# A change to a kernel

A Trainium2 kernel in raw Bass. Each change is traced through the code before it is run; then its result is given, and at the end why.

## The inputs

From the reference program:

~~~python
kernel_name = 'mk_vit_tower_d2_tok_img1024_r4_0c822b'
~~~

The reference program's inputs, by name, type and shape:

~~~text
x: float32 [32, 3, 96, 96]
L0_tok_W: float32 [768, 256]
L0_tok_b: float32 [256]
L0_tok_cls_token: float32 [1, 1, 256]
L0_tok_pos_embedding: float32 [1, 37, 256]
L0_tok_gamma: float32 [256]
L0_tok_beta: float32 [256]
L0_attn_time_maa_x: float32 [1, 1, 256]
L0_attn_time_maa_w: float32 [1, 1, 256]
L0_attn_time_maa_k: float32 [1, 1, 256]
L0_attn_time_maa_v: float32 [1, 1, 256]
L0_attn_time_maa_r: float32 [1, 1, 256]
L0_attn_time_maa_w1: float32 [256, 128]
L0_attn_time_maa_w2: float32 [4, 32, 256]
L0_attn_time_decay: float32 [1, 1, 256]
L0_attn_time_decay_w1: float32 [256, 64]
L0_attn_time_decay_w2: float32 [64, 256]
L0_attn_time_faaaa: float32 [16, 16]
L0_attn_W_r: float32 [256, 256]
L0_attn_W_k: float32 [256, 256]
L0_attn_W_v: float32 [256, 256]
L0_attn_W_o: float32 [256, 256]
L0_attn_ln_g: float32 [256]
L0_attn_ln_b: float32 [256]
L0_ffn_router_w: float32 [8, 256]
L0_ffn_w1: float32 [8, 1024, 256]
L0_ffn_w2: float32 [8, 256, 1024]
L0_ffn_expert_scale: float32 [8]
L1_attn_Wq: float32 [256, 512]
L1_attn_Wkv: float32 [256, 1024]
L1_attn_Wout: float32 [512, 256]
L1_attn_lambda_q1: float32 [32]
L1_attn_lambda_k1: float32 [32]
L1_attn_lambda_q2: float32 [32]
L1_attn_lambda_k2: float32 [32]
L1_attn_gamma: float32 [64]
L1_ffn_router_weight: float32 [32, 256]
L1_ffn_e_score_bias: float32 [32]
L1_ffn_gate_up_proj: float32 [32, 256, 256]
L1_ffn_down_proj: float32 [32, 256, 128]
L1_ffn_shared_gate_w: float32 [256, 256]
L1_ffn_shared_up_w: float32 [256, 256]
L1_ffn_shared_down_w: float32 [256, 256]
~~~

## The kernel

This version passes the check below. Parts that the changes do not touch are left out, as marked.

~~~python
import concourse.bass as bass
from concourse import mybir
from contextlib import ExitStack
F32 = mybir.dt.float32
F32R = mybir.dt.float32r
BF16 = mybir.dt.bfloat16
ALU = mybir.AluOpType
ACT = mybir.ActivationFunctionType
AX = mybir.AxisListType
P = 128
IMAGES, SEQ, C = 32, 37, 256
PATCHES = SEQ - 1
TOK = IMAGES * SEQ
KH = C // P
CH_IMAGES = 8
CH = CH_IMAGES * SEQ
CHUNKS = IMAGES // CH_IMAGES
STREAMS = CHUNKS
# ... lines 19 to 22 left out
GT = 74
TILES = TOK // GT
EROWS = 34
# ... lines 26 to 28 left out
HEADS, HD = 8, 32
LAMBDA_INIT = 0.8 - 0.6 * 2.718281828459045 ** -0.3
PAIRS = IMAGES // 2
CHUNK_PAIRS = CH_IMAGES // 2
QP = 64
# ... lines 34 to 39 left out
class Norm:
    def __init__(self, sem, name):
# ... lines 42 to 44 left out
        self.spread, self.normed = sem(f"{name}_spread"), sem(f"{name}_normed")
# ... lines 46 to 49 left out
        self.top, self.take = sb("top", [GT, TILES, 8]), sb("take", [GT, TILES, 8])
# ... lines 51 to 54 left out
    def __init__(self, eng, sem, it=0, per=0):
        self.eng, self.sem, self.base, self.n, self.per = eng, sem, it * per, 0, per
# ... lines 57 to 69 left out
        last = pe.matmul(c.stat[s], c.mean_w[:, :], halves[k], start=(k == 0), stop=(k == KH - 1))
# ... lines 71 to 82 left out
def norm_centre_dve(dve, c, nm, s, n, src):
    dve.wait_ge(nm.mean_ready, n)
    dve.tensor_tensor(c.xc[s][:, :, :], src, over_halves(c.stat[s]), ALU.subtract).then_inc(nm.centred, 1)
# ... lines 86 to 97 left out
def norm_scale_dve(dve, c, nm, s, n, out):
    dve.wait_ge(nm.spread, n)
    dve.tensor_tensor(out, c.xc[s][:, :, :], over_halves(c.stat[s]), ALU.mult).then_inc(nm.normed, 1)
def staggered(stages):
    for t in range(STREAMS + max(lag for lag, stage in stages)):
        for lag, stage in sorted(stages, key=lambda x: -x[0]):
            if 0 <= t - lag < STREAMS:
                stage(t - lag)
def in_turn(stages):
    for lag, stage in stages:
        for s in range(STREAMS):
            stage(s)
# ... lines 110 to 113 left out
def norm_stages_act(act, c, nm, lag):
    return [(lag, lambda s: norm_square_act(act, c, nm, s, s + 1)),
            (lag + 1, lambda s: norm_std_act(act, c, nm, s, s + 1))]
# ... lines 117 to 120 left out
def setup_stream_buffers(ctx, nc, c, tag, area=None):
    sb = lambda name, shape, dt=F32: ctx.enter_context(nc.sbuf_tensor(f"{tag}_{name}", shape, dt))
    if area is None:
        c.xc, c.sq, c.xn = ([sb(f"{name}{s}", [P, KH, CH]) for s in range(STREAMS)] for name in ("xc", "sq", "xn"))
    else:
        c.xc, c.sq, c.xn = ([area[:, (i * STREAMS + s) * KH * CH:(i * STREAMS + s + 1) * KH * CH]
                             .rearrange("p (k n) -> p k n", k=KH) for s in range(STREAMS)] for i in range(3))
    c.std = [sb(f"std{s}", [GT, CH // GT]) for s in range(STREAMS)]
    c.diag = [sb(f"diag{s}", [GT, CH // GT, GT]) for s in range(STREAMS)]
    c.ps = [ctx.enter_context(nc.psum_tensor(f"{tag}_ps{s}", [P, 2, 512], F32)) for s in range(STREAMS)]
    c.stat = [c.ps[s][:, 0, 0:CH] for s in range(STREAMS)]
    c.var = [c.ps[s][0:GT, 0, CH:CH + CH // GT] for s in range(STREAMS)]
def phase_tokens(nc, c):
    with ExitStack() as ctx:
        sb = lambda name, shape, dt=F32: ctx.enter_context(nc.sbuf_tensor(name, shape, dt))
# ... lines 136 to 141 left out
        xn = c.xn
# ... lines 143 to 156 left out
        sem = c.sem
# ... lines 158 to 173 left out
        with nc.Block() as block:
            @block.sync
            def _(sp):
                sp.dma_start(wtok[:, :, :], d["wtok"]).then_inc(first_loaded, 16)
                sp.dma_start(patches[0], d["patches"][0]).then_inc(x_loaded[0], 16)
                for dst, src in ((c.vec[:, :], d["vec"]), (pos[:, :, :], d["pos"]),
                                 (c.mean_w[:, :], d["mean_w"]), (c.ident_c[:, :], d["ident_c"])):
                    sp.dma_start(dst, src).then_inc(norm_loaded, 16)
                for s in S2[1:]:
                    sp.dma_start(patches[s], d["patches"][s]).then_inc(x_loaded[s], 16)
                for dst, src in ((w_lora[:, :, :], d["w_lora"]),
                                 (w_lora2[:, :], d["w_lora2"]), (w_rkv[:, :, :, :], d["w_rkv"]),
                                 (w_decay[:, :, :], d["w_decay"]), (w_decay2[:, :], d["w_decay2"]),
                                 (head_ones[:, :], d["head_ones"])):
                    sp.dma_start(dst, src).then_inc(consts_loaded, 16)
                sp.dma_start(pick_id[:, :], d["pick_id"]).then_inc(pick_loaded, 16)
                sp.dma_start(c.w_o[:, :, :], d["w_o"]).then_inc(c.late_loaded, 16)
                sp.dma_start(c.router0[:, :, :], d["router0"]).then_inc(c.late_loaded, 16)
                sp.dma_start(c.escale[:, :], d["escale"].partition_broadcast(GT)).then_inc(c.late_loaded, 16)
                sp.dma_start(c.red[:, :, :], d["red"]).then_inc(c.scan_tables_loaded, 16)
                load_first_units_sp(sp, c, d["moe0"])
            CONSTS, NORM_CONSTS = 6 * 16, 4 * 16
            @block.tensor
            def _(pe):
# ... lines 198 to 264 left out
            def _(dve):
                dve.memset(c.eps[:, :], LN_EPS).then_inc(start_ready, 1)
                dve.wait_ge(norm_loaded, NORM_CONSTS)
                for k in range(KH):
                    dve.tensor_scalar(pos[:, k, 1:SEQ], pos[:, k, 1:SEQ], c.vcol("tok_b", k), None, ALU.add).then_inc(pos_ready, 1)
                    dve.tensor_scalar(pos[:, k, 0:1], pos[:, k, 0:1], c.vcol("cls", k), None, ALU.add).then_inc(pos_ready, 1)
                dve.wait_ge(pos_ready, 2 * KH)
                n = [s + 1 for s in S2]
                at = [slice(s * CH, (s + 1) * CH) for s in S2]
# ... lines 274 to 283 left out
                def residual(s):
                    norm_scale_dve(dve, c, n0, s, n[s], xn[s][:, :, :])
                    dve.wait_ge(n0.normed, n[s])
# ... lines 287 to 293 left out
                def mix_input(s):
                    norm_scale_dve(dve, c, n1, s, n[s], xn[s][:, :, :])
                    dve.wait_ge(n1.normed, n[s])
# ... lines 297 to 331 left out
            def _(act):
# ... lines 333 to 335 left out
                at = [slice(s * CH, (s + 1) * CH) for s in S2]
                def tanh_mix(s):
                    act.wait_ge(lora_ready, n[s])
                    act.activation(tanh_m[s][:, :], c.ps[s][:, 0, 0:CH], ACT.Tanh).then_inc(tanh_ready, 1)
                in_turn(norm_stages_act(act, c, n0, 1) + norm_stages_act(act, c, n1, 4) + [(7, tanh_mix)])
                for s in S2:
                    act.wait_ge(decay1_ready, n[s])
                    act.activation(tanh_d[s][:, :], c.ps[s][0:64, 0, 0:CH], ACT.Tanh).then_inc(decay_tanh, 1)
# ... lines 344 to 348 left out
                for s in S2:
                    act.wait_ge(evacuated, s + 1)
                    act.activation(c.w[:, :, at[s]], c.sq[s][:, :, :], ACT.Exp, scale=-1.0).then_inc(decay_done, 1)
                for f, dst in ((1, c.k), (2, None), (3, c.r)):
                    for s in S2:
                        act.wait_ge(proj_ready, f * STREAMS + s + 1)
                        out = vf[s][:, :, :] if dst is None else dst[:, :, at[s]]
                        if f == 2:
                            act.activation(c.hi[:, :, at[s]], c.ps[s][:, :, 0:CH], ACT.Copy).then_inc(v_hi_done, 1)
                        act.activation(out, c.ps[s][:, :, 0:CH], ACT.Copy).then_inc(evacuated, 1)
            @block.gpsimd
            def _(pool):
                at = [slice(s * CH, (s + 1) * CH) for s in S2]
                pool.wait_ge(pick_loaded, 16)
                pool.tensor_copy(c.pick[:, :, :], pick_id[:, :].unsqueeze(2).to_broadcast([3 * EROWS, EROWS, P])).then_inc(pick_ready, 1)
                for f in range(4):
                    for s in S2:
                        pool.wait_ge(mix_applied, f * STREAMS + s + 1)
                        if f == 0:
                            pool.wait_ge(lora_ready, s + 1)
                        elif f == 1:
                            pool.wait_ge(decay1_ready, s + 1)
                        else:
                            pool.wait_ge(proj_ready, (f - 1) * STREAMS + s + 1)
                        pool.tensor_tensor(xf[s][:, :, :], mixed[s][:, :, :], xn[s][:, :, :], ALU.add).then_inc(xf_ready, 1)
                for s in S2:
                    pool.wait_ge(evacuated, 2 * STREAMS + s + 1)
                    pool.wait_ge(v_hi_done, s + 1)
                    pool.tensor_tensor(c.lo[:, :, at[s]], vf[s][:, :, :],
                                       c.hi[:, :, at[s]].bitcast(F32), ALU.subtract).then_inc(v_lo_done, 1)
def phase_scan(nc, c):
    SPAN = 2 * CH
# ... lines 381 to 383 left out
    with ExitStack() as ctx:
        sb = lambda name, shape, dt=F32: ctx.enter_context(nc.sbuf_tensor(name, shape, dt))
        sem = c.sem
# ... lines 387 to 391 left out
        py = ctx.enter_context(nc.psum_tensor("py", [P, 2, 512], F32))
# ... lines 393 to 403 left out
        with nc.Block() as block:
            @block.tensor
            def _(pe):
                pe.wait_ge(sel_ready, 16)
                pe.wait_ge(c.scan_tables_loaded, 16)
                def repeat_v(i, j):
# ... lines 410 to 412 left out
                    for q in range(2):
                        for a, part in enumerate((c.hi, c.lo)):
                            at = i * SPAN + q * CH
# ... lines 416 to 443 left out
            def _(dve):
# ... lines 445 to 447 left out
                dve.memset(c.w[:, :, :].rearrange("p k (b t) -> p (k b) t", t=SEQ)[:, :, 0:1], 0.0).then_inc(w_zeroed, 1)
# ... lines 449 to 456 left out
                def take_y(i):
                    dve.wait_ge(summed, i * HS + (HS + SLOTS))
                    dve.tensor_tensor(by_bank(span(c.y, i)), py[:, :, 0:CH], by_bank(span(c.y, i)), ALU.add).then_inc(y_done, 1)
                def body(i, first, last):
                    for j in range(HS):
# ... lines 462 to 467 left out
                        dve.tensor_tensor_scan(state[j % SLOTS][:, :], span(c.w, i), kv[j % SLOTS][:, :], 0.0,
                                               op0=ALU.mult, op1=ALU.add).then_inc(scanned, 1)
# ... lines 470 to 476 left out
            def _(pool):
                pool.dma_start(sel[:, :, :], c.dram["sel"]).then_inc(sel_ready, 16)
                for b in range(SLOTS):
                    pool.memset(rs[b][:, :], 0.0).then_inc(rs_ready, 1)
                pool.wait_ge(rs_ready, SLOTS)
                with pool.Fori(0, HALVES) as i:
                    for j in range(HS):
                        pool.wait_ge(scanned, i * HS + j + 1)
                        wait_alone(c, pool, summed, i * HS + j + 1)
                        im = lambda t: t[:, :].rearrange("p (b t) -> p b t", t=SEQ)
                        rv = flat(c.r)[:, bass.ds(i * SPAN, SPAN)].rearrange("p (b t) -> p b t", t=SEQ)
                        pool.tensor_tensor(im(rs[j % SLOTS])[:, :, 1:SEQ], im(state[j % SLOTS])[:, :, 0:SEQ - 1], rv[:, :, 1:SEQ],
                                           ALU.mult).then_inc(rs_ready, 1)
def gate_weights_dve(dve, act_sems, c, r, experts, top, logits):
    exp_in, exp_out = act_sems
    E, T = experts, TILES
    link = Link(dve, r.step)
    two = top == 2
    ex = lambda ap: ap.unsqueeze(2).to_broadcast([GT, T, E])
    link(dve.tensor_reduce(r.m[:, :], logits, AX.X, ALU.max))
    dve.tensor_tensor(r.a[:, :, 0:E], logits, ex(r.m[:, :]), ALU.subtract).then_inc(exp_in, 1)
# ... lines 498 to 508 left out
        last = dve.max(r.top[:, t, :], chosen_from[:, t, 0:E])
# ... lines 510 to 512 left out
        last = dve.match_replace(r.rest[:, t, 0:E + 8], r.take[:, t, :], chosen_from[:, t, 0:E + 8], PICKED)
    link(last)
    link(dve.tensor_scalar(r.picked[:, :, 0:E], r.rest[:, :, 0:E], PICKED, None, ALU.is_equal))
    if two:
        dve.tensor_tensor(r.a[:, :, 0:E], r.p[:, :, 0:E], ex(r.top[:, :, 0]), ALU.subtract).then_inc(exp_in, 1)
# ... lines 518 to 521 left out
    link(dve.tensor_reduce(r.m[:, :], r.a[:, :, 0:E], AX.X, ALU.add))
# ... lines 523 to 525 left out
    link(dve.tensor_tensor(r.a[:, :, 0:E], r.a[:, :, 0:E], ex(r.m[:, :]), ALU.mult))
    if two:
        link(dve.tensor_tensor(r.a[:, :, 0:E], r.a[:, :, 0:E],
                               c.escale[:, :].unsqueeze(1).to_broadcast([GT, T, E]), ALU.mult))
    part = lambda i: r.parts[:, :, i * EROWS:i * EROWS + E]
    link(dve.tensor_copy(part(0), r.a[:, :, 0:E]))
# ... lines 532 to 538 stand in the diff
        sb = lambda name, shape, dt=F32: ctx.enter_context(nc.sbuf_tensor(f"{tag}_{name}", shape, dt))
        sem = lambda name: c.sem(f"{tag}_{name}")
        setup_stream_buffers(ctx, nc, c, tag)
        xn = c.xn
        if rwkv_out:
# ... lines 544 to 553 left out
        def over_rms(eng, s, signal):
            pairs = slice(s * CHUNK_PAIRS, (s + 1) * CHUNK_PAIRS)
# ... lines 556 to 559 left out
        hi_done, lo_done = sem("hi_done"), sem("lo_done")
# ... lines 561 to 563 left out
        router = c.router0 if top == 2 else c.router1
        exps = 2 if top == 2 else 1
        NX_LAG = 4 if rwkv_out else 3
        HT = TILES // 2
        turned_rows = [c.ps[1 + half][0:3 * EROWS, 1, :].bitcast(BF16)[:, 0:HT * GT] for half in range(2)]
        with nc.Block() as block:
# ... lines 570 to 575 stand in the diff
                pe.wait_ge(c.late_loaded, c.late_count[tag] * 16)
                n = [s + 1 for s in S2]
                at = [slice(s * CH, (s + 1) * CH) for s in S2]
                def y_of(s):
                    return [c.y[:, k, at[s]] for k in range(KH)]
                def turn_o(half, s):
                    if half:
# ... lines 583 to 585 left out
                    for m in range(2):
                        block = 2 * half + m
                        for p in range(CHUNK_PAIRS):
                            last = pe.matmul(c.ps[s][:, m, p * GT:(p + 1) * GT],
                                             c.o_tok[:, s * CHUNK_PAIRS + p, block * P:(block + 1) * P],
                                             c.ident_f[:, :], start=True, stop=True)
                    last.then_inc(oT_out if half == 0 else oT2_out, 1)
                def project(s, weights, source, blocks):
# ... lines 594 to 607 left out
                def logits(s):
                    pe.wait_ge(nx.normed, n[s])
# ... lines 610 to 626 left out
            def _(dve):
# ... lines 628 to 636 left out
                at = [slice(s * CH, (s + 1) * CH) for s in S2]
                def y_of(s):
                    return c.y[:, :, at[s]]
                def affine(s):
                    norm_scale_dve(dve, c, ny, s, n[s], xn[s][:, :, :])
                    dve.wait_ge(ny.normed, n[s])
# ... lines 643 to 646 left out
                def add(s):
                    dve.wait_ge(wo_mm, n[s])
                    hv = c.h[:, :, at[s]]
                    dve.tensor_tensor(hv, c.ps[s][:, :, 0:CH], hv, ALU.add).then_inc(h_added, 1)
# ... lines 651 to 656 left out
                else:
                    dve.wait_ge(rms_done, 1)
                    dve.tensor_scalar(c.o_ms[:, :, :], c.o_ms[:, :, :], 1e-8, None, ALU.add).then_inc(rms_steps, 1)
# ... lines 660 to 672 left out
            def _(act):
                n = [s + 1 for s in S2]
                def copy_turned(half, s):
                    act.wait_ge(oT_out if half == 0 else oT2_out, n[s])
                    act.activation(oT[s][:, 2 * half:2 * half + 2, :], c.ps[s][:, :, 0:CH],
                                   ACT.Copy).then_inc(oT_done if half == 0 else oT2_done, 1)
                if rwkv_out:
                    in_turn(norm_stages_act(act, c, ny, 0))
                    mixing = []
                else:
                    act.activation(c.o_ms[:, :, :], c.o_ms[:, :, :], ACT.Sqrt, scale=1.0 / 64).then_inc(rms_done, 1)
                    mixing = [(0, lambda s: copy_turned(0, s)), (1, lambda s: copy_turned(1, s))]
                staggered(mixing + norm_stages_act(act, c, nx, NX_LAG))
                for i in range(exps):
                    act.wait_ge(exp_in, i + 1)
                    act.activation(r.e[:, :, 0:E], r.a[:, :, 0:E], ACT.Exp).then_inc(exp_out, 1)
                for half in range(2):
                    act.wait_ge(turned, (half + 1) * HT)
                    act.activation(c.gates[:, half * HT * GT:(half + 1) * HT * GT], turned_rows[half], ACT.Copy).then_inc(rows_done, 1)
                act.wait_ge(rows_done, 2)
            @block.gpsimd
            def _(pool):
                n = [s + 1 for s in S2]
                at = [slice(s * CH, (s + 1) * CH) for s in S2]
                if not rwkv_out:
                    pool.wait_ge(rms_steps, 2)
                    over_rms(pool, S2[-1], o_normed_pool)
                for s in S2:
                    pool.wait_ge(nx.normed, n[s])
                    pool.tensor_copy(c.hi[:, :, at[s]], xn[s][:, :, :]).then_inc(hi_done, 1)
                    pool.wait_ge(hi_done, n[s])
                    pool.tensor_tensor(c.lo[:, :, at[s]], xn[s][:, :, :],
                                       c.hi[:, :, at[s]].bitcast(F32), ALU.subtract).then_inc(lo_done, 1)
def load_first_units_sp(sp, c, weights):
# ... lines 707 to 713 stand in the diff
    with ExitStack() as ctx:
        sb = lambda name, shape, dt=F32: ctx.enter_context(nc.sbuf_tensor(f"{tag}_{name}", shape, dt))
        sem = lambda name: c.sem(f"{tag}_{name}")
        raw, pick = c.raw, c.pick
# ... lines 718 to 727 left out
        hi_done, split_done = sem("w_hi"), sem("w_split")
# ... lines 729 to 736 left out
        def whole(eng, body):
# ... lines 738 to 740 left out
            for i in range(LOOPS * 2, units):
                body(i, i % 2, i // 2, i + 1 < units)
        def chunk_of(b, ch):
            return slice(E_AT[ch], E_AT[ch + 1]), E_AT[ch + 1] - E_AT[ch], (b * E_CHUNKS + ch) % 2
        up_at = lambda t, k, j: t[:, (k * UP + j) * P:(k * UP + j + 1) * P]
        down_at = lambda t, j, m: t[:, KH * UP * P + j * C + m * P:KH * UP * P + j * C + (m + 1) * P]
        with nc.Block() as block:
            @block.sync
            def _(sp):
                if after:
                    after(sp)
                with sp.Fori(0, (units - 2) // 2) as it:
                    for b in range(2):
                        sp.wait_ge(split_done, it * 2 + b + 1)
                        sp.dma_start(raw[b][:, 0:WIDTH], weights[it * 2 + b + 2]).then_inc(loaded[b], 16)
# ... lines 756 to 761 stand in the diff
                        sp.wait_ge(added, (units - 1) * E_CHUNKS + ch + 2)
                        sp.dma_start(c.dram["out"][:, :, at].rearrange("k p n -> p k n"), c.h[:, :, at]).then_inc(c.stored, 16)
                    sp.wait_ge(c.stored, 16 * E_CHUNKS)
            @block.gpsimd
            def _(pool):
                def split(i, b):
                    pool.tensor_copy(whi[b][:, :], raw[b][:, 0:WIDTH]).then_inc(hi_done, 1)
                    pool.wait_ge(hi_done, i)
                    pool.tensor_tensor(wlo[b][:, :], raw[b][:, 0:WIDTH], whi[b][:, :].bitcast(F32), ALU.subtract).then_inc(split_done, 1)
                pool.wait_ge(first_split, 2)
                pool.sem_inc(split_done, 1)
                split(1, 1)
                with pool.Fori(0, (units - 2) // 2) as it:
                    for b in range(2):
                        pool.wait_ge(down_out, (it * 2 + b + 1) * E_CHUNKS)
                        wait_alone(c, pool, loaded[b], (it + 1) * 16)
                        split(it * 2 + b + 2, b)
                if units % 2:
# ... lines 780 to 785 stand in the diff
                    v = i * E_CHUNKS + ch
                    at, w, q = chunk_of(b, ch)
                    for j in range(UP):
                        if gated and j % 2:
                            pe.wait_ge(multiplied, v * 2 + j // 2 + 1)
                        else:
                            pe.wait_ge(act_done, v * acts + (j // 2 if gated else j) + 1)
                        n = 0
                        for wt, xt in ((whi, c.hi), (wlo, c.hi), (whi, c.lo)):
                            for k in range(KH):
                                last = pe.matmul(pu[j][:, 0:w], up_at(wt[b], k, j), xt[:, k, at], start=(n == 0), stop=(n == 5))
                                n += 1
                        last.then_inc(up_out, 1)
                    for a in range(EXP):
                        g = a if gated else q
                        pe.wait_ge(weighted, v + (2 if gated else 1))
                        row = pair * 4 + 2 * b + a if gated else pair
                        last = pe.matmul(pg[g][:, 0:w], pick[:, row, :] if isinstance(row, int) else pick[:, bass.ds(row, 1), :].rearrange("r o p -> r (o p)"),
                                         c.gates[:, at], start=True, stop=True)
                    last.then_inc(gate_out, 1)
                def go_down(i, b, ch):
                    at, w, q = chunk_of(b, ch)
# ... lines 808 to 821 left out
                def body(i, b, pair, more):
                    for ch in range(E_CHUNKS):
                        if ch + 1 < E_CHUNKS:
                            go_up(i, b, pair, ch + 1)
                        elif more:
                            pe.wait_ge(split_done, i + 2)
# ... lines 828 to 831 left out
            def _(act):
                act.wait_ge(c.first_loaded, first_count)
                for part in (UP_PART, DOWN_PART):
                    act.activation(whi[0][:, part], raw[0][:, part], ACT.Copy).then_inc(first_hi, 1)
                def body(i, b, pair, more):
                    for ch in range(E_CHUNKS):
                        v = i * E_CHUNKS + ch
                        at, w, q = chunk_of(b, ch)
                        o = act_out[q]
                        act.wait_ge(weighted, v + 1)
                        for j in range(acts):
                            bank = 2 * j if gated else j
                            act.wait_ge(up_out, v * UP + bank + 1)
                            act.activation(o[:, j, 0:w], pu[bank][:, 0:w], ACT.Silu).then_inc(act_done, 1)
                        act.wait_ge(weighted, v + 1 + 2)
                        act.activation(hhi[q][:, :, 0:w], hid[q][:, :, 0:w], ACT.Copy).then_inc(hi_ready, 1)
                whole(act, body)
            @block.vector
            def _(dve):
                for i, part in enumerate((UP_PART, DOWN_PART)):
                    dve.wait_ge(first_hi, i + 1)
                    dve.tensor_tensor(wlo[0][:, part], raw[0][:, part], whi[0][:, part].bitcast(F32),
                                      ALU.subtract).then_inc(first_split, 1)
# ... lines 855 to 859 left out
                def weigh(i, b, ch):
                    v = i * E_CHUNKS + ch
                    at, w, q = chunk_of(b, ch)
# ... lines 863 to 879 left out
                    dve.tensor_tensor(hlo[q][:, :, 0:w], hid[q][:, :, 0:w], hhi[q][:, :, 0:w].bitcast(F32), ALU.subtract).then_inc(hid_split, 1)
                def add(i, b, ch):
                    at, w, q = chunk_of(b, ch)
                    dve.wait_ge(down_out, i * E_CHUNKS + ch + 1)
                    hv = c.h[:, :, at]
                    dve.tensor_tensor(hv, pd[:, :, 0:w], hv, ALU.add).then_inc(added, 1)
                weigh(0, 0, 0)
                def body(i, b, pair, more):
                    for ch in range(E_CHUNKS):
                        if ch + 1 < E_CHUNKS:
                            weigh(i, b, ch + 1)
                        elif more:
                            weigh(i + 1, 1 - b, 0)
                        add(i, b, ch)
# ... lines 894 to 907 stand in the diff
        sb = lambda name, shape, dt=F32: ctx.enter_context(nc.sbuf_tensor(f"qkv_{name}", shape, dt))
        sem = lambda name: c.sem(f"qkv_{name}")
        setup_stream_buffers(ctx, nc, c, "qkv", c.pair_area)
        xn = c.xn
        lam_t, lam_s = sb("lam_t", [P, 2, HD]), sb("lam_s", [P, 2])
# ... lines 913 to 943 stand in the diff
                def stage(g):
                    return lambda s: project(g, s)
# ... lines 946 to 951 stand in the diff
                        dst, src = (c.q, c.k)[g // 2][:, (g % 2) * 2:(g % 2) * 2 + 2, at[s]], c.ps[s][:, :, 0:CH]
                    else:
                        first = s * CHUNK_PAIRS + (g - 4) * 2
                        dst, src = c.v[:, first:first + 2, :], c.ps[s][0:GT, :, :]
# ... lines 956 to 968 stand in the diff
                dve.tensor_reduce(lam_s[:, :], lam_t[:, :, :], AX.X, ALU.add).then_inc(lam_ready, 1)
                link(dve.tensor_scalar(c.gam[:, :], c.gam[:, :], 1.0 - LAMBDA_INIT, None, ALU.mult))
                link(dve.tensor_scalar(c.w_out[:, :, :], c.w_out[:, :, :], c.gam[:, 0:1], None, ALU.mult))
                dve.wait_ge(lam_exp, 1)
                link(dve.tensor_tensor(c.neg_lam[:, :], lam_s[:, 1:2], lam_s[:, 0:1], ALU.subtract))
                link(dve.tensor_scalar(c.neg_lam[:, :], c.neg_lam[:, :], -LAMBDA_INIT, None, ALU.add))
            @block.gpsimd
            def _(pool):
                for t in c.k_diag + c.q_pad + c.wts:
                    pool.memset(t[:], 0.0).then_inc(zeroed, 1)
                pool.wait_ge(zeroed, 6)
def sweep(eng, stages):
    lags = [lag for lag, stage in stages]
    first = max(lags) + max(lags) % 2
    loops = (PAIRS - first) // 2
    def peeled(steps):
        for t in steps:
            for lag, stage in stages:
                if 0 <= t - lag < PAIRS:
                    stage(t - lag, (t - lag) % 2)
    peeled(range(first))
    with eng.Fori(0, loops) as it:
        for u in range(2):
            for lag, stage in stages:
                stage(it * 2 + (first + u - lag), (u - lag) % 2)
    peeled(range(first + 2 * loops, PAIRS + max(lags)))
def phase_pairs(nc, c):
    COMPS, G = 2 * HEADS, 4
    with ExitStack() as ctx:
# ... lines 998 to 1006 stand in the diff
        score = [pb(f"score{b}", [P, 2, 512]) for b in range(2)]
        turned_w = pb("turned_w", [GT, 2, 512])
        o_ps = [pb(f"o{b}", [GT, 512]) for b in range(2)]
        k_placed, q_placed, scored, maxed, topped, exp_done = sem("k_placed"), sem("q_placed"), sem("scored"), sem("maxed"), sem("topped"), sem("exp_done")
        den_steps, den_done, scaled, combined = sem("den_steps"), sem("den_done"), sem("scaled"), sem("combined")
        turned, wT_done, o_out, squared, ms_done = sem("turned"), sem("wT_done"), sem("o_out"), sem("squared"), sem("ms_done")
        by_bank = lambda ap: ap.rearrange("p (a c) t -> p a c t", a=2)
        of_pair = lambda x, rows, t: x[rows, :, bass.ds(t * 2 * SEQ, 2 * SEQ)].rearrange("p m (b t) -> p m b t", b=2)
        with nc.Block() as block:
            @block.tensor
            def _(pe):
                def scores(t, b):
# ... lines 1019 to 1021 left out
                    for img in range(2):
                        for m in range(G):
                            last = pe.matmul(score[b][QP * img:QP * img + QP, m // 2, (m % 2) * G * SEQ:(m % 2 + 1) * G * SEQ],
# ... lines 1025 to 1028 left out
                def turn(t, b):
                    pe.wait_ge(combined, t + 3)
# ... lines 1031 to 1045 left out
            @block.scalar
            def _(act):
                act.sem_inc(exp_done, 2)
                act.sem_inc(wT_done, 1)
                act.sem_inc(squared, 2)
                def place_q(t, b):
                    wait_alone(c, act, scored, t + 1)
                    act.activation(c.q_pad[b][:, :, :, 0:SEQ], of_pair(c.q, slice(0, P), t), ACT.Copy)
                    rows = slice(P - HD, P)
# ... lines 1055 to 1062 stand in the diff
                    act.activation(wT[b][:, :, :].rearrange("p (a h) t -> p a (h t)", a=2),
                                   turned_w[:, :, 0:4 * GT], ACT.Copy).then_inc(wT_done, 1)
                def copy_o(t, b):
                    act.wait_ge(o_out, t + 3)
                    act.activation(c.o_tok[:, t, :] if isinstance(t, int) else
                                   c.o_tok[:, bass.ds(t, 1), :].rearrange("p o d -> p (o d)"), o_ps[b][:, :], ACT.Copy)
# ... lines 1069 to 1071 left out
            @block.vector
            def _(dve):
                dve.sem_inc(topped, 2)
                dve.sem_inc(ms_done, 2)
                def place_k(t, b):
                    wait_alone(c, dve, scored, t + 1)
                    for g in range(G - 1):
                        rows = slice(HD * g, HD * g + HD)
                        last = dve.tensor_copy(c.k_diag[b][rows, :, :, g, :], of_pair(c.k, rows, t))
                    last.then_inc(k_placed, 1)
                def less_top(t, b):
                    dve.wait_ge(scored, t + 3)
# ... lines 1084 to 1095 stand in the diff
                    dve.tensor_scalar(den[b][:, 1::2], den[b][:, 1::2], c.neg_lam[:, 0:1], None, ALU.mult).then_inc(den_done, 1)
                def mean_squares(t, b):
                    dve.wait_ge(squared, t + 3)
                    dve.tensor_reduce(c.o_ms[:, t, :] if isinstance(t, int) else
                                      c.o_ms[:, bass.ds(t, 1), :].rearrange("p o h -> p (o h)"),
                                      o_sq[b][:, :].rearrange("p (h d) -> p h d", d=64), AX.X, ALU.add).then_inc(ms_done, 1)
                sweep(dve, [(0, place_k), (2, less_top), (3, denominators), (6, mean_squares)])
            @block.gpsimd
            def _(pool):
                pool.sem_inc(scored, 2)
                pool.sem_inc(combined, 2)
                pool.sem_inc(turned, 2)
                pool.sem_inc(o_out, 2)
# ... lines 1109 to 1115 stand in the diff
                    pool.wait_ge(turned, t + 1)
                    for img in range(2):
                        rows = slice(QP * img, QP * img + QP)
                        last = pool.tensor_tensor(c.wts[b][rows, :, SEQ * img:SEQ * img + SEQ],
                                                  e[rows, 0::2, :], e[rows, 1::2, :], ALU.add)
                    last.then_inc(combined, 1)
                sweep(pool, [(3, combine)])
def tower(nc, dram, stop="all"):
    with ExitStack() as ctx:
        sb = lambda name, shape, dt=F32: ctx.enter_context(nc.sbuf_tensor(name, shape, dt))
        c = Shared()
        c.dram = dram
        c.taken = []
        def sem(name):
            s = nc.alloc_semaphore(name)
            c.taken.append(s)
            return s
        c.sem = sem
# ... lines 1134 to 1140 left out
        c.raw = [sb(f"raw{b}", [P, RAW]) for b in range(2)]
        c.pick = sb("pick", [3 * EROWS, EROWS, P], BF16)
        c.hi, c.lo = sb("hi", [P, KH, TOK], F32R), sb("lo", [P, KH, TOK], F32R)
        c.w_o = sb("w_o", [P, KH, C])
        c.router0, c.router1 = sb("router0", [P, KH, 8]), sb("router1", [P, KH, 32])
        c.escale, c.score_bias = sb("escale", [GT, 8]), sb("score_bias", [GT, 32])
        c.gates = sb("gates", [3 * EROWS, TOK], BF16)
# ... lines 1148 to 1153 stand in the diff
        def phase(build, *args, **named):
            build(nc, c, *args, **named)
            nc.clear_and_free_semaphores(c.taken)
            nc.all_engine_barrier()
            c.taken = []
        with ExitStack() as rwkv:
# ... lines 1160 to 1162 left out
            phase(phase_tokens)
            phase(phase_scan)
            phase(phase_route, "route0", 8, 2, True)
        if stop != "rwkv":
            with ExitStack() as attention:
# ... lines 1168 to 1186 stand in the diff
    import numpy as np
    import concourse.bacc as bacc
    from concourse.bass_utils import run_bass_kernel_spmd
    nc = bacc.Bacc("TRN2", target_bir_lowering=False, num_devices=1)
# ... lines 1191 to 1243 left out
    dram = {name: nc.dram_tensor(f"in_{name}", v.shape, mybir.dt.from_np(v.dtype), kind="ExternalInput").ap()
            for name, v in ((n[3:], v) for n, v in arrays.items())}
    dram["out"] = nc.dram_tensor("out", (KH, P, TOK), F32, kind="ExternalOutput").ap()
# ... lines 1247 to 1249 left out
~~~

## The check

Each version is built for the chip and then run in the instruction-level simulator with its race detector on. The run must end, and the outputs must be finite and agree with the reference within bounds. A version can fail by a data race, a semaphore race, a deadlock, NaN or inf, wrong values, a read of memory that it has not written, or a refusal by the build. The simulator fills memory that was never written with NaN and refuses most reads of bytes that still belong to an earlier tile.

## Change 1, to the kernel above

~~~diff
--- before.py
+++ after.py
@@ -532,7 +532,7 @@
     link(dve.tensor_tensor(r.a[:, :, 0:E], r.a[:, :, 0:E], part(0), ALU.subtract))
     link(dve.tensor_copy(part(1), r.a[:, :, 0:E]))
     dve.tensor_tensor(part(2), r.a[:, :, 0:E], part(1), ALU.subtract).then_inc(r.parts_ready, 1)
-def phase_route(nc, c, tag, experts, top, rwkv_out):
+def phase_route(nc, c, tag, experts, top, rwkv_out, next_weights=None):
     S2 = range(STREAMS)
     E = experts
     with ExitStack() as ctx:
@@ -570,6 +570,8 @@
             @block.sync
             def _(sp):
                 sp.dma_start(ident[:, :], c.dram["ident"][0:GT, 0:GT]).then_inc(c.ident_loaded, 16)
+                if next_weights is not None:
+                    load_first_units_sp(sp, c, next_weights)
             @block.tensor
             def _(pe):
                 pe.wait_ge(c.ident_loaded, 16 * (1 if rwkv_out else 2))
@@ -707,7 +709,7 @@
     width = weights.shape[2]
     for b in range(2):
         sp.dma_start(c.raw[b][:, 0:width], weights[b]).then_inc(c.first_loaded, 16)
-def phase_experts(nc, c, tag, units, gated, weights, first_count, after=None, store=False):
+def phase_experts(nc, c, tag, units, gated, weights, first_count, after=None, projections=False, store=False):
     UP, DOWN = 4, 2 if gated else 4
     WIDTH = KH * UP * P + DOWN * C
     EXP = 2 if gated else 1
@@ -756,6 +758,8 @@
                 if units % 2:
                     sp.wait_ge(split_done, units - 2)
                     sp.dma_start(raw[0][:, 0:WIDTH], weights[units - 1]).then_inc(loaded[0], 16)
+                if projections:
+                    load_projections_sp(sp, c, split_done, units)
                 if store:
                     for ch in range(E_CHUNKS):
                         at, w, q = chunk_of(0, ch)
@@ -780,6 +784,8 @@
                     pool.wait_ge(down_out, (units - 2) * E_CHUNKS)
                     pool.wait_ge(loaded[0], units // 2 * 16)
                     split(units - 1, 0)
+                if projections:
+                    split_projections_pool(pool, c)
             @block.tensor
             def _(pe):
                 def go_up(i, b, pair, ch):
@@ -894,14 +900,28 @@
                 whole(dve, body)
 def load_attention_sp(sp, c):
     d = c.dram
-    for dst, src in ((c.wqkv[:, :, :, :], d["wqkv"]), (c.w_out[:, :, :], d["w_out"]),
+    for dst, src in ((c.w_out[:, :, :], d["w_out"]),
                      (c.pair_ident[:, :], d["pair_ident"]), (c.ident_f[:, :], d["ident_f"]),
                      (c.lam4[:, :, :].rearrange("p a d -> p (a d)"), d["lambdas"].partition_broadcast(P)),
                      (c.gam[0:64, :], d["gamma1"]), (c.gam[64:P, :], d["gamma1"])):
         sp.dma_start(dst, src).then_inc(c.attn_loaded, 16)
     sp.dma_start(c.router1[:, :, :], d["router1"]).then_inc(c.late_loaded, 16)
     sp.dma_start(c.score_bias[:, :], d["score_bias"].partition_broadcast(GT)).then_inc(c.late_loaded, 16)
-ATTN_LOADS = 7
+ATTN_LOADS = 6
+QKV_PARTS = (slice(0, 2), slice(2, 3))
+def load_projections_sp(sp, c, split_done, units):
+    for b, part in enumerate(QKV_PARTS):
+        sp.wait_ge(split_done, units - 1 + b)
+        width = (part.stop - part.start) * KH * 512
+        sp.dma_start(c.raw[b][:, 0:width], c.dram["wqkv"][:, part].rearrange("p a k n -> p (a k n)")).then_inc(c.wqkv_loaded, 16)
+def split_projections_pool(pool, c):
+    for b, part in enumerate(QKV_PARTS):
+        hi, lo = (t[:, part].rearrange("p a k n -> p (a k n)") for t in (c.wqkv_hi, c.wqkv_lo))
+        raw = c.raw[b][:, 0:(part.stop - part.start) * KH * 512]
+        pool.wait_ge(c.wqkv_loaded, (b + 1) * 16)
+        pool.tensor_copy(hi, raw).then_inc(c.wqkv_split, 1)
+        pool.wait_ge(c.wqkv_split, 2 * b + 1)
+        pool.tensor_tensor(lo, raw, hi.bitcast(F32), ALU.subtract).then_inc(c.wqkv_split, 1)
 def phase_qkv(nc, c):
     S2 = range(STREAMS)
     with ExitStack() as ctx:
@@ -913,31 +933,31 @@
         nm = c.norm("attn_norm")
         GROUPS = 6
         proj_out, evacuated = ([sem(f"{name}{g}") for g in range(GROUPS)] for name in ("proj_out", "evacuated"))
+        hi_done, lo_done = sem("hi_done"), sem("lo_done")
         link_sem, lam_ready, lam_exp, zeroed = sem("link"), sem("lam_ready"), sem("lam_exp"), sem("zeroed")
         n = [s + 1 for s in S2]
         at = [slice(s * CH, (s + 1) * CH) for s in S2]
         with nc.Block() as block:
-            @block.sync
-            def _(sp):
-                load_first_units_sp(sp, c, c.dram["moe1"])
             @block.tensor
             def _(pe):
-                pe.wait_ge(c.attn_loaded, ATTN_LOADS * 16)
+                pe.wait_ge(c.wqkv_split, 2 * len(QKV_PARTS))
                 def project(g, s):
                     if g == 0:
-                        pe.wait_ge(nm.normed, n[s])
+                        pe.wait_ge(lo_done, n[s])
                     else:
                         pe.wait_ge(evacuated[g - 1], n[s])
+                    passes = [(wt, xt, k) for wt, xt in ((c.wqkv_hi, c.hi), (c.wqkv_lo, c.hi), (c.wqkv_hi, c.lo)) for k in range(KH)]
                     for half in range(2):
-                        for k in range(KH):
+                        for i, (wt, xt, k) in enumerate(passes):
+                            start, stop = i == 0, i == len(passes) - 1
                             if g < 4:
                                 m = (g % 2) * 2 + half
-                                last = pe.matmul(c.ps[s][:, half, 0:CH], c.wqkv[:, g // 2, k, m * P:(m + 1) * P],
-                                                 xn[s][:, k, :], start=(k == 0), stop=(k == KH - 1))
+                                last = pe.matmul(c.ps[s][:, half, 0:CH], wt[:, g // 2, k, m * P:(m + 1) * P],
+                                                 xt[:, k, at[s]], start=start, stop=stop)
                             else:
-                                p = (g - 4) * 2 + half
-                                last = pe.matmul(c.ps[s][0:GT, half, :], xn[s][:, k, p * GT:(p + 1) * GT],
-                                                 c.wqkv[:, 2, k, :], start=(k == 0), stop=(k == KH - 1))
+                                first = s * CH + ((g - 4) * 2 + half) * GT
+                                last = pe.matmul(c.ps[s][0:GT, half, :], xt[:, k, first:first + GT],
+                                                 wt[:, 2, k, :], start=start, stop=stop)
                     last.then_inc(proj_out[g], 1)
                 def residual_of(s):
                     return [c.h[:, k, at[s]] for k in range(KH)]
@@ -946,6 +966,9 @@
                 in_turn(norm_stages_pe(pe, c, nm, 0, residual_of) + [(3 + g, stage(g)) for g in range(GROUPS)])
             @block.scalar
             def _(act):
+                def round_x(s):
+                    act.wait_ge(nm.normed, n[s])
+                    act.activation(c.hi[:, :, at[s]], xn[s][:, :, :], ACT.Copy).then_inc(hi_done, 1)
                 def take(g, s):
                     act.wait_ge(proj_out[g], n[s])
                     if g < 4:
@@ -956,13 +979,17 @@
                     act.activation(dst, src, ACT.Copy).then_inc(evacuated[g], 1)
                 def stage(g):
                     return lambda s: take(g, s)
-                in_turn(norm_stages_act(act, c, nm, 0) + [(3 + g, stage(g)) for g in range(GROUPS)])
+                in_turn(norm_stages_act(act, c, nm, 0) + [(2, round_x)] + [(3 + g, stage(g)) for g in range(GROUPS)])
                 act.wait_ge(lam_ready, 1)
                 act.activation(lam_s[:, :], lam_s[:, :], ACT.Exp).then_inc(lam_exp, 1)
             @block.vector
             def _(dve):
+                def left_of_x(s):
+                    dve.wait_ge(hi_done, n[s])
+                    dve.tensor_tensor(c.lo[:, :, at[s]], xn[s][:, :, :], c.hi[:, :, at[s]].bitcast(F32),
+                                      ALU.subtract).then_inc(lo_done, 1)
                 in_turn(norm_stages_dve(dve, c, nm, 0, lambda s: c.h[:, :, at[s]],
-                                        lambda s: norm_scale_dve(dve, c, nm, s, n[s], xn[s][:, :, :])))
+                                        lambda s: norm_scale_dve(dve, c, nm, s, n[s], xn[s][:, :, :])) + [(2, left_of_x)])
                 dve.wait_ge(c.attn_loaded, ATTN_LOADS * 16)
                 link = Link(dve, link_sem)
                 link(dve.tensor_tensor(lam_t[:, :, :], c.lam4[:, 0::2, :], c.lam4[:, 1::2, :], ALU.mult))
@@ -998,9 +1025,7 @@
         sb = lambda name, shape, dt=F32: ctx.enter_context(nc.sbuf_tensor(f"pr_{name}", shape, dt))
         pb = lambda name, shape: ctx.enter_context(nc.psum_tensor(f"pr_{name}", shape, F32))
         sem = lambda name: c.sem(f"pr_{name}")
-        used = c.wqkv[:, :, :, :].rearrange("p a k n -> p (a k n)")
-        dif, ex = ([used[:, (2 * i + b) * COMPS * SEQ:(2 * i + b + 1) * COMPS * SEQ].rearrange("p (c t) -> p c t", t=SEQ)
-                    for b in range(2)] for i in range(2))
+        dif = [sb(f"dif{b}", [P, COMPS, SEQ]) for b in range(2)]
         top, den = [sb(f"top{b}", [P, COMPS]) for b in range(2)], [sb(f"den{b}", [P, COMPS]) for b in range(2)]
         wT = [sb(f"wT{b}", [GT, HEADS, GT]) for b in range(2)]
         o_sq = [sb(f"o_sq{b}", [GT, 512]) for b in range(2)]
@@ -1055,8 +1080,7 @@
                     act.activation(c.k_diag[b][rows, :, :, G - 1, :], of_pair(c.k, rows, t), ACT.Copy).then_inc(q_placed, 1)
                 def exponentials(t, b):
                     act.wait_ge(topped, t + 3)
-                    act.wait_ge(combined, t + 1)
-                    act.activation(ex[b][:, :, :], dif[b][:, :, :], ACT.Exp, scale=HD ** -0.5).then_inc(exp_done, 1)
+                    act.activation(dif[b][:, :, :], dif[b][:, :, :], ACT.Exp, scale=HD ** -0.5).then_inc(exp_done, 1)
                 def copy_turned(t, b):
                     act.wait_ge(turned, t + 3)
                     act.wait_ge(o_out, t + 1)
@@ -1084,12 +1108,12 @@
                     sc = score[b][:, :, 0:2 * G * SEQ].rearrange("p a (c t) -> p a c t", t=SEQ)
                     dve.tensor_reduce(top[b][:, :].rearrange("p (a c) -> p a c", a=2), sc, AX.X, ALU.max).then_inc(maxed, 1)
                     dve.wait_ge(maxed, t + 1)
-                    dve.wait_ge(exp_done, t + 1)
+                    dve.wait_ge(combined, t + 1)
                     dve.tensor_tensor(by_bank(dif[b][:, :, :]), sc,
                                       by_bank(top[b][:, :].unsqueeze(2).to_broadcast([P, COMPS, SEQ])), ALU.subtract).then_inc(topped, 1)
                 def denominators(t, b):
                     dve.wait_ge(exp_done, t + 3)
-                    dve.tensor_reduce(den[b][:, :], ex[b][:, :, :], AX.X, ALU.add).then_inc(den_steps, 1)
+                    dve.tensor_reduce(den[b][:, :], dif[b][:, :, :], AX.X, ALU.add).then_inc(den_steps, 1)
                     dve.wait_ge(den_steps, t * 2 + 1)
                     dve.reciprocal(den[b][:, :], den[b][:, :]).then_inc(den_steps, 1)
                     dve.wait_ge(den_steps, t * 2 + 2)
@@ -1109,7 +1133,7 @@
                 def combine(t, b):
                     pool.wait_ge(combined, t + 2)
                     pool.wait_ge(den_done, t + 1)
-                    e = ex[b]
+                    e = dif[b]
                     pool.tensor_tensor(e[:, :, :], e[:, :, :], den[b][:, :].unsqueeze(2).to_broadcast([P, COMPS, SEQ]),
                                        ALU.mult).then_inc(scaled, 1)
                     pool.wait_ge(scaled, t + 1)
@@ -1148,6 +1172,7 @@
         c.late_loaded, c.scan_tables_loaded = c.sem("late_loaded"), c.sem("scan_tables_loaded")
         c.passed = c.sem("passed")
         c.first_loaded = c.sem("first_loaded")
+        c.wqkv_loaded, c.wqkv_split = c.sem("wqkv_loaded"), c.sem("wqkv_split")
         c.ident_loaded, c.stored, c.attn_loaded = c.sem("ident_loaded"), c.sem("stored"), c.sem("attn_loaded")
         c.late_count = {"route0": 3, "route1": 5}
         c.taken = []
@@ -1168,19 +1193,20 @@
                 ab = lambda name, shape, dt=F32: attention.enter_context(nc.sbuf_tensor(name, shape, dt))
                 c.w_out, c.pair_ident, c.ident_f = ab("w_out", [P, 4, C]), ab("pair_ident", [P, GT]), ab("ident_f", [GT, GT])
                 c.lam4, c.gam, c.neg_lam = ab("lam4", [P, 4, HD]), ab("gam", [P, 1]), ab("neg_lam", [P, 1])
-                c.wqkv = ab("wqkv", [P, 3, KH, 512])
-                phase(phase_experts, "moe0", 16, False, dram["moe0"], 32, lambda sp: load_attention_sp(sp, c))
+                c.wqkv_hi, c.wqkv_lo = ab("wqkv_hi", [P, 3, KH, 512], F32R), ab("wqkv_lo", [P, 3, KH, 512], F32R)
+                phase(phase_experts, "moe0", 16, False, dram["moe0"], 32, lambda sp: load_attention_sp(sp, c), projections=True)
                 c.pair_area, c.o_ms = ab("pair_area", [P, PAIRS * 512]), ab("o_ms", [GT, PAIRS, HEADS])
                 c.o_tok = c.pair_area[0:GT, :].rearrange("p (a n) -> p a n", n=512)
                 with ExitStack() as heads:
                     hb = lambda name, shape: heads.enter_context(nc.sbuf_tensor(f"at_{name}", shape, F32))
                     c.q, c.k, c.v = hb("q", [P, 4, TOK]), hb("k", [P, 4, TOK]), hb("v", [GT, PAIRS, 512])
-                    c.k_diag = [hb(f"k_diag{b}", [P, 4, 2, 4, SEQ]) for b in range(2)]
-                    c.q_pad = [hb(f"q_pad{b}", [P, 4, 2, QP]) for b in range(2)]
+                    diag, pad = 4 * 2 * 4 * SEQ, 4 * 2 * QP
+                    c.k_diag = [c.raw[b][:, 0:diag].rearrange("p (m b g t) -> p m b g t", m=4, b=2, g=4) for b in range(2)]
+                    c.q_pad = [c.raw[b][:, diag:diag + pad].rearrange("p (m b t) -> p m b t", m=4, b=2) for b in range(2)]
                     c.wts = [hb(f"wts{b}", [P, HEADS, GT]) for b in range(2)]
                     phase(phase_qkv)
                     phase(phase_pairs)
-                phase(phase_route, "route1", 32, 6, False)
+                phase(phase_route, "route1", 32, 6, False, dram["moe1"])
             phase(phase_experts, "moe1", 17, True, dram["moe1"], 64, store=True)
 STOP = "all"
 def kernel(**inputs):
~~~

### Trace

1. The diff, hunk by hunk.
 - `phase_route` gains `next_weights`. Its SP loads the first two units into `c.raw[0]` and `c.raw[1]`, on `first_loaded`.
 - `phase_experts` gains `projections`: SP calls `load_projections_sp`, Pool calls `split_projections_pool`.
 - `load_attention_sp` drops `wqkv`, and `ATTN_LOADS` goes from 7 to 6. New semaphores in `tower` are `wqkv_loaded` and `wqkv_split`.
 - `phase_qkv` drops the SP block. PE waits on `wqkv_split` and `lo_done` and makes three F32R passes. ACT gains `round_x`, DVE gains `left_of_x`.
 - `phase_pairs` uses `dif[b]` in place of `ex[b]`, and moves the wait on `combined` from ACT to DVE.
 - `tower` allocates `wqkv_hi` and `wqkv_lo` as F32R. `k_diag` and `q_pad` become views of `c.raw[b]`. `route1` receives `dram["moe1"]`.

2. Do the views of `raw` fit? A moe0 unit is 2·4·128 + 4·256 = 2048 floats wide. The first projection part is 2·2·512 = 2048 floats, the second 1024. `k_diag` takes 4·2·4·37 = 1184 and `q_pad` 4·2·64 = 512, so 1696 together. A buffer that holds moe0 units holds them all.

3. Can the projection loads overwrite weights not yet split? `units` is 16. `pool.sem_inc(split_done, 1)` accounts for unit 0, and unit i brings the count to i + 1. SP's loop has 7 trips: trip 0 loads units 2 and 3 after counts 1 and 2, trip 3 loads 8 and 9 after 7 and 8, and trip 6 loads 14 and 15 after 13 and 14. The new waits are 15 for b = 0 and 16 for b = 1. Unit 14 is the last in `raw[0]` and its split gives 15; unit 15 is the last in `raw[1]` and gives 16. `sp.wait_ge(split_done, units - 1 + b)` therefore protects both buffers.

4. Who signals that the new contents have landed? Both DMAs use one semaphore: `.then_inc(c.wqkv_loaded, 16)`. SP issues the first at count 15 and the second at count 16. Between them stands only the wait on `split_done`, which concerns Pool's reads of unit 15. Nothing there waits for the first projection DMA to finish, so both can be in flight.

5. What does Pool wait for? Its first trip has `pool.wait_ge(c.wqkv_loaded, (b + 1) * 16)` with b = 0, so 16, and then copies `raw[0]`. The total to come is 32. The Trainium skill's page "DMA: Bandwidth & Descriptors" says each DMA's increment of 16 is made of pieces from engines that finish independently, that completion is not FIFO per issuing engine, and that two DMAs in flight on one semaphore can satisfy a wait before the first has landed. So 16 may be met partly by the second. Can Pool's own order prevent this? Pool passes `split(15, 1)`, whose completion releases the second DMA, and only then relies on the value 16. Nothing on Pool holds the second DMA back until the first wait has passed. Two different increments can meet this wait.

6. Is the same pattern present elsewhere? `norm_loaded` is waited at its total of 64, `attn_loaded` at its total of 96, and `first_loaded` at `first_count`, its total so far. `loaded[b]` and `x_loaded[s]` are kept per slot. The wait on 16 of 32 is a new kind here. The wait on 32 for b = 1 is a total and is sound.

7. `wqkv_split`: Pool raises it to 1, waits for 1, subtracts to 2, copies to 3, waits for 3, and subtracts to 4. PE in qkv waits for `2 * len(QKV_PARTS)` = 4. The names are created before `c.taken = []`, so the phase clear leaves them alone. Every increment comes from Pool in sequence, and the copy-to-subtract dependence has its wait.

8. Does removing PE's wait on `attn_loaded` expose `ident_f` or `w_out`? DVE still waits for 6·16 in qkv, and the phase barrier follows before route1 uses them. The six listed DMAs match the constant.

9. New qkv chain: ACT writes `c.hi` after `normed`, DVE writes `c.lo` after `hi_done`, PE starts at `lo_done`. In `in_turn` order DVE finishes all scales before `left_of_x`, and ACT finishes all norm stages before `round_x`, so no cycle forms. PSUM `ps[s]` is overwritten only after DVE's scale has read it, since `lo_done` follows `normed`. Both F32R operands of each matmul are written through F32R outputs, and the accumulation starts at i = 0 and stops at i = 5.

10. In-place `dif`: combine(t − 2) brings `combined` to 2 + (t − 2) + 1 = t + 1, and `less_top(t)` waits for exactly that. At t = 0 and 1 the initial 2 suffices. At t = 8 the count 9 means pair 6 is combined, and at t = 15 the count 16 means pair 13. ACT's exponential waits on `topped`, and combine waits on `den_done`. The reuse closes.

11. `raw` in the attention phases: the Pool memsets in qkv come after the moe0 barrier, and the moe1 load has moved to route1, after pairs. It brings `first_loaded` to 64, which moe1's ACT awaits. No overlap remains there.

12. Space: in pairs the change adds 12288 + 4736 bytes per partition and removes 13568, a net growth of 3456. Several allocations are left out and the printed ones are large, so an exact total cannot be formed; a refusal stays possible but is not shown.

13. Weighing: most of the movement closes by counts and barriers. The one open place is Pool's wait for 16 on `wqkv_loaded` while two unordered DMAs feed it. On any schedule that wait can be met by either DMA's increments, which a check of semaphore ordering should report before values are compared. The data race on `raw[0]` follows from the same fault. The forecast is a semaphore race.

Verdict before the run: it fails with a semaphore race (chance of passing: 13 in 100).

### Result

The version failed with a semaphore race.

~~~text
SemaphoreRace: SP (I-2266) increments semaphore 104:wqkv_loaded from 16 to 32 and is not ordered after Pool (I-2310)'s wait for it >= 16, which can be met by SP (I-2264) (incremented it to 16) and also by this update: on hardware the wait may pass after either.
~~~

## Trying a fix

Steps 4 and 5 found this. SP's I-2264 is the first projection load and I-2266 the second, both on `wqkv_loaded`; I-2310 is Pool's wait for 16. Each load needs its own semaphore, so that no increment of the `raw[1]` load can stand for `raw[0]`. No other printed wait shows this slip.

~~~diff
--- before.py
+++ after.py
@@ -914,10 +914,10 @@
         sp.wait_ge(split_done, units - 1 + b)
         width = (part.stop - part.start) * KH * 512
-        sp.dma_start(c.raw[b][:, 0:width], c.dram["wqkv"][:, part].rearrange("p a k n -> p (a k n)")).then_inc(c.wqkv_loaded, 16)
+        sp.dma_start(c.raw[b][:, 0:width], c.dram["wqkv"][:, part].rearrange("p a k n -> p (a k n)")).then_inc(c.wqkv_loaded[b], 16)
 def split_projections_pool(pool, c):
     for b, part in enumerate(QKV_PARTS):
         hi, lo = (t[:, part].rearrange("p a k n -> p (a k n)") for t in (c.wqkv_hi, c.wqkv_lo))
         raw = c.raw[b][:, 0:(part.stop - part.start) * KH * 512]
-        pool.wait_ge(c.wqkv_loaded, (b + 1) * 16)
+        pool.wait_ge(c.wqkv_loaded[b], 16)
         pool.tensor_copy(hi, raw).then_inc(c.wqkv_split, 1)
         pool.wait_ge(c.wqkv_split, 2 * b + 1)
@@ -1173,5 +1173,5 @@
         c.passed = c.sem("passed")
         c.first_loaded = c.sem("first_loaded")
-        c.wqkv_loaded, c.wqkv_split = c.sem("wqkv_loaded"), c.sem("wqkv_split")
+        c.wqkv_loaded, c.wqkv_split = [c.sem(f"wqkv_loaded{b}") for b in range(2)], c.sem("wqkv_split")
         c.ident_loaded, c.stored, c.attn_loaded = c.sem("ident_loaded"), c.sem("stored"), c.sem("attn_loaded")
         c.late_count = {"route0": 3, "route1": 5}
~~~

Each semaphore now receives exactly one increment of 16, and Pool waits for that total before it reads the matching buffer. The patch costs one more semaphore and no SBUF, and both loads can still overlap. The remaining risk is a second fault in the qkv or pairs phase that the race hid; the counts in steps 7, 9 and 10 hold, so a pass is expected. Chance of passing: 88 in 100.

The patched version passed the check.

The pass confirms that Pool's two waits now each count one load, and it bears out the forecast that no second fault was hidden behind the race in the simulator; the patched version was not run on a chip. The patch cures the fault, adds no order between the loads and gives up nothing of the change; it costs one more semaphore. A semaphore for each load was not the only cure, as the text before the run had it: SP could instead have waited for 16 on `wqkv_loaded` before it issued the second load, which would have kept the two loads from overlapping. The change's other hunks passed only together, so none is proven alone.

## Why change 1 failed

The message says that Pool's wait may pass after either load's increment. The rule behind it stands in the Trainium skill's page "DMA: Bandwidth & Descriptors": completion is not FIFO per issuing engine, and two DMAs in flight on one semaphore can fill each other's counts. Before the change `wqkv` was one of seven loads on `attn_loaded`, and PE waited for all of them with `pe.wait_ge(c.attn_loaded, ATTN_LOADS * 16)`, so the order in which they landed did not matter.

A chip could be harmed too: Pool may copy and subtract from `raw[0]` while part of it still holds unit 14's weights, giving wrong `wqkv_hi` and `wqkv_lo` (not run).

The trace in hindsight. The forecast of the trace was right, and steps 4 and 5 decided it. Recounting the unit order gives the same values: counts 15 and 16 release the two loads, and `combined` reaches t + 1 after pair t − 2.

Step 12 left the space total open because allocations are left out; the failing version was already built and run, and the patched version keeps the same buffers, so that doubt is settled. Step 13's data race on `raw[0]` is the same fault seen at the buffer, and the patched version does not show it. The passing run also bears out the closings of steps 3 and 7 to 11 in the simulator.

To carry over. When a change adds several DMAs that increment one semaphore, check every wait below their total: unless the later DMA is issued only after that wait has passed, or after the increments that it counts have arrived, the count does not say which load landed.
